# A change to a kernel

A Trainium2 kernel in raw Bass. Each change is traced through the code before it is run; then its result is given, and at the end why.

## The inputs

The reference program's inputs, by name, type and shape:

~~~text
x: float32 [50000, 64]
src: int32 [25000]
dst: int32 [25000]
edge_attr_2: float32 [25000, 2]
edge_attr_3: float32 [25000, 3]
L0_gnn_W1: float32 [25, 64, 64]
L0_gnn_root1: float32 [64, 64]
L0_gnn_bias1: float32 [64]
L0_gnn_W2: float32 [25, 64, 64]
L0_gnn_root2: float32 [64, 64]
L0_gnn_bias2: float32 [64]
L1_gnn_Wd1: float32 [3, 64]
L1_gnn_bd1: float32 [64]
L1_gnn_g1: float32 [64]
L1_gnn_b1: float32 [64]
L1_gnn_Wd2: float32 [64, 64]
L1_gnn_bd2: float32 [64]
L1_gnn_g2: float32 [64]
L1_gnn_b2: float32 [64]
L1_gnn_W1: float32 [64, 64]
L1_gnn_W2: float32 [64, 64]
L1_gnn_W3: float32 [64, 64]
~~~

## The kernel

This version passes the check below. Parts that the changes do not touch are left out, as marked.

~~~python
from contextlib import ExitStack
import concourse.bass as bass
from concourse import mybir
F32 = mybir.dt.float32
BF16 = mybir.dt.bfloat16
I32 = mybir.dt.int32
ALU = mybir.AluOpType
ACT = mybir.ActivationFunctionType
AX = mybir.AxisListType.X
P = 128
C = 64
K = 5
TPG = 4
EG = TPG * P
# ... lines 15 to 27 left out
class Group:
    def __init__(self, h, off):
        self.h, self.off = h, off
    def __add__(self, d):
        return Group(self.h, self.off + d)
    def __sub__(self, d):
        return Group(self.h, self.off - d)
    @property
    def parity(self):
        return self.off % 2
    def times(self, per, plus=0):
        if self.h is None:
            return per * self.off + plus
        return self.h * (UNROLL * per) + (per * self.off + plus)
    def slot(self, slots):
        return self.off % slots
    def uses(self, per, slots=2):
        fillings = per * (self.off // slots + 1)
        return fillings if self.h is None else self.h * (UNROLL // slots * per) + fillings
    def from_end(self, groups, per, plus=0):
        return self.h * (-UNROLL * per) + (per * (groups - 1 - self.off) + plus) if self.h is not None \
            else per * (groups - 1 - self.off) + plus
    def within(self, n, first=0):
        return self.h is not None or first <= self.off < n
class Steps:
    def __init__(self, sem, names):
        self.sem, self.names = sem, names.split()
    def at(self, g, name=None):
# ... lines 56 to 59 left out
def wait(eng, steps, g, name=None):
    value = steps.at(g, name)
    if not isinstance(value, int) or value > 0:
        eng.wait_ge(steps.sem, value)
def wait_fill(eng, sems, g, per):
    value = g.uses(per, len(sems))
    if not isinstance(value, int) or value > 0:
        eng.wait_ge(sems[g.slot(len(sems))], value)
def build(nc, a, out):
# ... lines 69 to 74 left out
    TILES = G * TPG
    MT = 2 * TPG
    MG = -(-TILES // MT)
# ... lines 78 to 83 left out
    with ExitStack() as ctx:
        def sb(name, shape, dt=F32):
            return ctx.enter_context(nc.sbuf_tensor(name, shape, dt))
        def sem(name):
            return ctx.enter_context(nc.semaphore(name))
# ... lines 89 to 101 left out
        ident = sb("ident", [P, P])
        zero = sb("zero", [P, U])
        pad16 = sb("pad16", [P, 2], BF16)
# ... lines 105 to 115 stand in the diff
        eps_col = sb("eps_col", [P, 1])
        Wqk = sb("Wqk", [P, 2, C])
        Wv = sb("Wv", [P, 2, C])
# ... lines 119 to 126 left out
        E3x = sb("E3x", [P, MG * MT, 4])
        DT = sb("DT", [P, MG * MT // 2, P])
# ... lines 129 to 131 left out
        class Arena:
            def __init__(self, start=0):
                self.at = start
            def take(self, shape, dt=F32):
                n = 1
                for d in shape[1:]:
                    n *= d
                words = n // 2 if dt == BF16 else n
                v = arena[0:shape[0], self.at:self.at + words]
                self.at += words
                assert self.at <= ARENA
                if dt != F32:
                    v = v.bitcast(dt)
                if len(shape) == 2:
                    return v
                if len(shape) == 3:
                    return v.rearrange("p (a b) -> p a b", a=shape[1])
                return v.rearrange("p (a b c) -> p a b c", a=shape[1], b=shape[2])
        first = Arena()
        rows_i = first.take([P, 4, 2 * P], I32)
        rows_f = first.take([P, 4, 2 * P])
        rows_r = first.take([P, 2, 2 * P], BF16)
        ends_r = first.take([P, 2 * P])
        begins_r = first.take([P, 2 * P])
        ea2 = first.take([P, 2, P * 2])
        ea3 = first.take([P, 2, P * 3])
        W4 = first.take([P, 4, C])
        squared = first.take([P, 4, C])
# ... lines 160 to 170 stand in the diff
        srow = [sb(f"srow{i}", [P, TPG, U]) for i in range(SLOTS)]
        lnc = sb("lnc", [P, 2 * TPG, C])
# ... lines 173 to 179 left out
        nx = [conv_mem.take([P, NPP, U]) for _ in (0, 1)]
        nt = [conv_mem.take([P, NPP, ROW]) for _ in (0, 1)]
        no = [conv_mem.take([P, NPP, U]) for _ in (0, 1)]
        nln, nq, nh = (conv_mem.take([P, NPP, C]) for _ in range(3))
        mlp_mem = Arena(conv_mem.at)
        V = conv_mem.take([P, TPG, K * C])
        ZT = [conv_mem.take([P, K, P]) for _ in (0, 1)]
        Z = [conv_mem.take([P, TPG // 2, K * P]) for _ in (0, 1)]
# ... lines 188 to 212 stand in the diff
        rec = [att_mem.take([P, TPG, C])]
        XT = [att_mem.take([P, EG]) for _ in (0, 1)]
        mx3 = [att_mem.take([P, MT * C]) for _ in (0, 1)]
        rec.append(att_mem.take([P, TPG, C]))
# ... lines 217 to 229 left out
        PREP = 10
        COLS = len(turns)
# ... lines 232 to 246 stand in the diff
        s_id = sem("ident_built")
        s_prep = sem("rows_prepared")
# ... lines 249 to 252 left out
        s_wc = sem("weights_centred")
# ... lines 254 to 258 left out
        def each(eng, step, before, after, n=G, ahead=2, first=0):
# ... lines 260 to 275 left out
        m1 = signals("mlp1", "turn turned")
        m2 = signals("mlp2", "first gelu product keep square var")
        m3 = signals("mlp3", "norm turn gelu")
        s_mvar, s_mroot = sem("mlp_variances"), sem("mlp_roots")
        def end_of(eng, steps_, n=G):
            eng.wait_ge(steps_.sem, n * len(steps_.names))
# ... lines 282 to 302 left out
        at = {
            "gathered": [sem(f"a_gathered_{i}") for i in range(SLOTS)], "scattered": [sem(f"a_scattered_{i}") for i in range(SLOTS)],
            "x1": steps("a_x1", "src dst"), "rstd": steps("a_rstd", "ln exp"),
            "bload": pair("a_bload"), "rload": pair("a_rload"), "cut": [sem(f"a_cut_{i}") for i in range(SLOTS)],
            "q": steps("a_q", "q1 q2"),
            "s1": steps("a_s1", "carry max rise"), "exp": steps("a_exp", "fall p gain d0"),
            "s2": steps("a_s2", "pv scan"), "rec": steps("a_rec", "ln exp"), "fin": steps("a_fin", "y out"),
# ... lines 310 to 314 left out
        def stores_done(eng, sems, per=16):
            for par in (0, 1):
                eng.wait_ge(sems[par], per * ((G + 1 - par) // 2))
        @block.sync
        def _(sp):
# ... lines 320 to 331 left out
            sp.wait_ge(s_mem, 3)
# ... lines 333 to 338 left out
            rows_of(2, 16, P, dst, -1)
            rows_of_rest(0, src)
# ... lines 341 to 351 stand in the diff
                sp.dma_start(d[P * P:TILES * P].rearrange("(t p) -> t p", p=P),
                             rows_r[0:ROWS1, k, P:2 * P]).then_inc(s_rst, 16)
            sp.dma_start(begins_d[TILES * P:TILES * P + 2].rearrange("(t p) -> t p", t=1), pad16[0:1, :]).then_inc(s_rst, 16)
            sp.dma_start(M2[0:1, :], zero[0:1, 0:C]).then_inc(s_m0, 16)
            def node_rows(view, g):
                if g.h is None and g.off == NGROUPS - 1:
# ... lines 358 to 367 left out
            sp.wait_ge(s_mem, 9)
# ... lines 369 to 395 left out
            def step2(g):
# ... lines 397 to 416 left out
                if (g - 1).within(G):
# ... lines 418 to 420 left out
                    sp.dma_start(MT2[:, bass.ds(n.from_end(G, EG), EG)], agg[n.parity]).then_inc(t["tstore"][n.parity], 16)
# ... lines 422 to 431 left out
            def step3(g):
                if (g + 2).within(G):
                    n = g + 2
                    wait(sp, at["full"], n - 2)
                    sp.sem_inc(sp_gate, 1)
                    sp.dma_start(runs[n.parity][:, :], MT2[:, bass.ds(n.times(EG), EG)]).then_inc(at["rload"][n.parity], 16)
                    wait(sp, at["s1"], n - SLOTS, "max")
# ... lines 439 to 450 left out
        def _(pool):
            pool.memset(ident[:, :], 0.0).then_inc(s_id, 1)
            pool.wait_ge(s_id, 1)
            pool.affine_select(out=ident[:, :], in_=ident[:, :], compare_op=ALU.not_equal, fill=1.0, base=0,
                               pattern=[[-1, P]], channel_multiplier=1).then_inc(s_id, 1)
            pool.iota(rowI[:, :], pattern=[[P, TILES]], base=1, channel_multiplier=1).then_inc(s_iota, 1)
            pool.wait_ge(s_mem, 7)
            pool.wait_ge(s_rows, ROW_LOADS)
            for i in (0, 1):
# ... lines 460 to 469 left out
                pool.dma_start(bias[i][:, :], a[f"L0_gnn_bias{i + 1}"].rearrange("(a c) -> a c", a=1)
                              .broadcast_to([P, C])).then_inc(s_w, 16)
            for q in (0, 1):
                pool.dma_start(Wqk[0:C, q, :], a["L1_gnn_W1"]).then_inc(s_w, 16)
                pool.dma_start(Wqk[C:P, q, :], a["L1_gnn_W2"]).then_inc(s_w, 16)
                pool.dma_start(Wv[C:P, q, :], a["L1_gnn_W3"]).then_inc(s_w, 16)
# ... lines 476 to 510 left out
            stores_done(pool, cs[1]["xstore"])
            t = cs[2]
            def step(g):
# ... lines 514 to 522 stand in the diff
                    pool.sem_inc(pool_gate, 1)
                    gather(n.slot(SLOTS), T1n, 0, ROW, t["gathered"])
                    gather(n.slot(SLOTS), T1n, 1, ROW, t["gathered"])
# ... lines 526 to 545 left out
        def _(act):
# ... lines 547 to 550 left out
            act.wait_ge(s_mem, 5)
            for buf, name in ((ea3, "edge_attr_3"), (ea2, "edge_attr_2")):
# ... lines 553 to 558 left out
                act.dma_start(buf[FULL1:FULL1 + 1, 1, 0:REST * v.shape[1]],
                              v[E - REST:E, :].rearrange("(t p) c -> t (p c)", t=1)).then_inc(s_rows, 16)
            act.wait_ge(s_mem, 7)
            for q in (0, 1):
                act.dma_start(Wd2[C * q:C * q + C, q, :], a["L1_gnn_Wd2"]).then_inc(s_mw, 16)
# ... lines 564 to 569 stand in the diff
                wait_fill(act, cs[1]["gathered"], g - 2, 16 * TPG)
                act.activation(gidx[g.parity][:, 0:TPG], back_tiles_of(srcI, g), ACT.Copy).then_inc(cs[1]["gidx"].sem, 1)
            def gidx2(g):
                wait_fill(act, cs[2]["gathered"], g - SLOTS, 32 * TPG)
                for k, t in ((0, srcI), (1, dstI)):
                    act.activation(gidx[g.slot(SLOTS)][:, k * TPG:(k + 1) * TPG], back_tiles_of(t, g), ACT.Copy)\
# ... lines 576 to 581 left out
            def hat_weights():
                act.wait_ge(s_hat, 2 * K)
                for A in (A0, A1):
                    act.activation(A[:, :, 0:K], A[:, :, 0:K], ACT.Relu, scale=-1.0, bias=knots[:, K:K + 1])\
                        .then_inc(s_hat, 1)
                act.wait_ge(s_hat, 2 * K + 2)
                act.activation(A0[:, :, K:KR], A0[:, :, 0:K - 1], ACT.Copy).then_inc(s_hat, 1)
# ... lines 589 to 591 left out
            act.dma_start(T1z[0], zero[0:ZP, :].unsqueeze(1).broadcast_to([ZP, N // ZP, U])).then_inc(s_zero, 16)
            act.wait_ge(s_col, ATTR_COLS)
# ... lines 594 to 602 stand in the diff
            def layer2(first, last):
                def gelu(n):
                    wait(act, m2["first"], Group(None, n))
                    wait(act, m2["product"], Group(None, n - 2))
                    act.activation(mg[n % 2], bank[n % 2][:, :], ACT.Gelu, scale=mcol["g1"][:, :],
                                   bias=mcol["b1"][:, :]).then_inc(m2["gelu"].sem, 1)
                gelu(first)
                for n in range(first, last):
                    if n + 1 < last:
                        gelu(n + 1)
                    if n == 1:
# ... lines 614 to 620 stand in the diff
            def conv(n):
                s = cs[n]
                def step(g):
                    def evacuate(g, j):
                        wait(act, s["turn"], g, f"t{j}")
                        first, chunks = (0, 2) if j % 2 == 0 else (2, 3)
                        act.activation(ZT[j // 2][:, first:first + chunks, :], bank[j % 2][:, 0:chunks * P], ACT.Relu)\
# ... lines 628 to 639 left out
                    if n == 2 and g.within(G):
                        wait(act, s["et"], g)
                        wait(act, s["er"], g - 1)
                        act.activation(ehT[:, :], bank[6][:, :], ACT.Relu).then_inc(s["ets"].sem, 1)
# ... lines 644 to 654 left out
                    if n == 1 and (g + 1).within(G):
                        wait(act, s["ncen"], g + 1)
                        wait(act, s["nvar"], g)
                        act.activation(nq[:, :, :], nln[:, :, :], ACT.Square).then_inc(s["nsq"].sem, 1)
                    if n == 1 and g.within(G):
                        wait(act, s["npe"], g, "nt")
                        act.activation(nhT[:, :], bank[6][:, :], ACT.Relu).then_inc(s["nts"].sem, 1)
                    if g.within(G):
                        evacuate(g, 3)
                    if n == 2 and g.within(G):
                        wait(act, s["npe"], g, "nt")
                        act.activation(nhT[:, :], bank[6][:, :], ACT.Relu).then_inc(s["nts"].sem, 1)
                    if n == 1 and ((g + 1).within(G) or (g + 2).within(G)):
                        wait(act, s["norm"], g + 2, "eps")
                        act.activation(jst[:, 4, :], jst[:, 2, :], ACT.Sqrt).then_inc(s["root"].sem, 1)
# ... lines 670 to 685 left out
            for g in (0, 1):
                wait_fill(act, cs[1]["gathered"], Group(None, G - 2 + g), 16 * TPG)
# ... lines 688 to 692 left out
            def copy_gidx(g):
                wait_fill(act, at["gathered"], g - SLOTS, 16 * TPG)
                act.activation(gidx[g.slot(SLOTS)][:, 0:TPG], tiles_of(idxI, g), ACT.Copy).then_inc(at["gidx"].sem, 1)
            for i in range(SLOTS):
                wait_fill(act, cs[2]["gathered"], Group(None, G - SLOTS + i), 32 * TPG)
# ... lines 698 to 702 left out
            def step(g):
                wait(act, m3["turn"], g)
                act.activation(DT[:, bass.ds(g.times(MT // 2), MT // 2), :],
                               bank[g.parity][:, :].rearrange("p (t e) -> p t e", e=P), ACT.Gelu,
                               scale=mcol["g2"][:, :], bias=mcol["b2"][:, :]).then_inc(m3["gelu"].sem, 1)
            each(act, step, 0, 0, MG)
            act.preload_act_table_set("natural_log_exp_and_others")
            def step(g):
                if (g - 1).within(G):
                    e = g - 1
                    wait_fill(act, at["scattered"], e - SLOTS, 16 * TPG)
                    act.activation(sidx[e.slot(SLOTS)][:, :], tiles_of(outI, e), ACT.Copy).then_inc(at["sidx"].sem, 1)
                if (g - 1).within(G):
# ... lines 716 to 720 left out
                    act.activation(rec[e.parity][:, :, :], rec[e.parity][:, :, :], ACT.Exp, scale=-1.0)\
                        .then_inc(at["rec"].sem, 1)
                if (g + 1).within(G):
                    e = g + 1
                    wait(act, at["xt"], e)
                    wait(act, at["ce"], e - 1)
                    act.activation(XR[:, :], bank[0][:, :], ACT.Copy).then_inc(at["xr"].sem, 1)
# ... lines 728 to 741 stand in the diff
                    wait(act, at["var"], e - 1)
                    act.activation(squares, bank[0][:, :], ACT.Square).then_inc(at["sq"].sem, 1)
                if (g + 1).within(G):
# ... lines 745 to 749 left out
                    act.activation(rstd[:, :], rstd[:, :], ACT.Exp, scale=-0.5).then_inc(at["rstd"].sem, 1)
            each(act, step, 3, 1, ahead=3)
        @block.tensor
        def _(pe):
            pe.wait_ge(s_id, 2)
            pe.wait_ge(s_prep, PREP)
            for n, (v, _) in enumerate(turns):
                if n >= 8:
                    pe.wait_ge(s_col, n - 7)
# ... lines 759 to 768 stand in the diff
                wait(pe, s["gelu"], g - 2)
                for q in range(MT // 2):
                    tr = pe.transpose(bank[g.parity][:, q * P:q * P + P], mx[g.parity][:, q * P:q * P + P],
                                      ident[:, :])
# ... lines 773 to 786 stand in the diff
                    if n + 1 < last:
                        layer1(n + 1)
                    wait(pe, m2["gelu"], Group(None, n))
                    wait(pe, m2["keep"], Group(None, n - 2))
                    for q in range(MT // 2):
# ... lines 792 to 799 stand in the diff
                def turn_z(g, j):
                    wait(pe, s["z"], g, f"z{j}")
# ... lines 802 to 806 left out
                    for c in range(chunks):
                        tr = pe.transpose(bank[j % 2][:, c * P:c * P + P],
                                          Z[g.parity][:, j // 2, (first + c) * P:(first + c + 1) * P], ident[:, :])
                    tr.then_inc(s["turn"].sem, 1)
# ... lines 811 to 825 left out
                def turn_messages(e):
# ... lines 827 to 829 left out
                    for j in range(TPG):
                        tr = pe.transpose(bank[4][0:C, j * P:j * P + P], msg[:, j, :], ident[:, :])
                    tr.then_inc(s["mt"].sem, 1)
                def turn_nodes(g):
# ... lines 834 to 839 left out
                    for q in range(4):
                        tr = pe.transpose(bank[6][:, q * P:q * P + P],
                                          nh[:, 2 * q:2 * q + 2, :].rearrange("p t c -> p (t c)"), ident[:, :])
                    tr.then_inc(s["npe"].sem, 1)
                def node_roots(g):
# ... lines 845 to 849 left out
                    for q in range(4):
                        mm = pe.matmul(bank[7][:, q * P:q * P + P], nhT[:, q * P:q * P + P], root[n - 1][:, :],
                                       start=True, stop=True)
                    mm.then_inc(s["npe"].sem, 1)
                def turn_ends(g):
# ... lines 855 to 857 left out
                    for j in range(TPG):
                        tr = pe.transpose(bank[6][:, j * P:j * P + P],
                                          (lnc, lnq)[g.parity][:, 2 * j:2 * j + 2, :].rearrange("p t c -> p (t c)"), ident[:, :])
                    tr.then_inc(s["et"].sem, 1)
                def end_roots(g):
                    wait(pe, s["ets"], g)
                    wait(pe, s["out"], g - 1, "acc")
                    for j in range(TPG):
                        mm = pe.matmul(bank[7][:, j * P:j * P + P], ehT[:, j * P:j * P + P], root[1][:, :],
                                       start=True, stop=True)
                    mm.then_inc(s["er"].sem, 1)
                def turn_back(e):
# ... lines 870 to 872 left out
                    for j in range(TPG):
                        tr = pe.transpose(bank[5][:, j * C:j * C + C], agg[e.parity][:, j * P:j * P + P],
                                          ident[0:C, 0:C])
                    tr.then_inc(s["at"].sem, 1)
# ... lines 877 to 908 left out
            def offsets(e, b, reader, name):
                wait(pe, at[reader], e - 2, name)
                pairs = DT[:, bass.ds(e.times(TPG // 2), TPG // 2), :]
                for j in (0, 1):
                    pe.matmul(bank[b + e.parity].rearrange("p (t h e) -> p h t e", h=2, e=P)[:, j],
                              spread[:, j, :], pairs, start=(j == 0), stop=False, skip_group_check=True)
            def step(g):
# ... lines 916 to 921 left out
                if (g + 1).within(G):
# ... lines 923 to 925 left out
                    pe.sem_inc(pe_gate, 1)
                    rows = x1[e.slot(SLOTS)].rearrange("p (t e) c -> p t (e c)", e=2)
# ... lines 928 to 934 stand in the diff
                    wait(pe, at["sq"], e)
                    wait(pe, at["rstd"], e - 1, "ln")
                    pe.sem_inc(pe_gate, 1)
                    pe.matmul(bank[7][:, :], means[:, :], squares, start=True, stop=True).then_inc(at["var"].sem, 1)
                if (g + 2).within(G):
                    e = g + 2
                    wait(pe, at["full"], e)
                    wait(pe, at["x1"], e - 1, "dst")
                    pe.sem_inc(pe_gate, 1)
                    for j in range(TPG):
                        tr = pe.transpose(bank[1][:, j * C:j * C + C], full[e.parity][:, j * P:j * P + P],
                                          ident[0:C, 0:C])
                    tr.then_inc(at["ft"].sem, 1)
                if g.within(G):
                    wait(pe, at["s2"], g, "scan")
                    wait(pe, at["fin"], g - 1, "y")
                    pe.sem_inc(pe_gate, 1)
                    for j in range(TPG):
                        tr = pe.transpose(bank[6][:, j * P:j * P + P], sums[g.parity][:, j * P:j * P + P],
                                          ident[:, :])
                    tr.then_inc(at["rt"].sem, 1)
            each(pe, step, 2, 0)
        @block.vector
        def _(dve):
# ... lines 959 to 962 left out
            V_.memset(rows_i[:, 0], 0).then_inc(s_mem, 1)
            V_.memset(rows_i[:, 1], int(SKIP)).then_inc(s_mem, 1)
# ... lines 965 to 972 stand in the diff
            V_.memset(knots[:, K:K + 1], 1.0)
            V_.memset(E3x[:, :, :], 1.0).then_inc(s_mem, 1)
            V_.memset(zero[:, :], 0.0).then_inc(s_mem, 1)
# ... lines 976 to 980 left out
            def centre_weights(n, w, p, b):
                total, mean = wsum[0:p, 0, 0:b], wsum[0:p, 1, 0:b]
                if n:
                    dve.wait_ge(s_wc, 3 * n)
                V_.tensor_reduce(total, w[:, :, :], AX, ALU.add).then_inc(s_wc, 1)
                dve.wait_ge(s_wc, 3 * n + 1)
                V_.tensor_scalar(mean, total, -1.0 / C, None, ALU.mult).then_inc(s_wc, 1)
                dve.wait_ge(s_wc, 3 * n + 2)
                V_.tensor_tensor(w[:, :, :], w[:, :, :], mean.unsqueeze(2).broadcast_to([p, b, C]), ALU.add)\
                    .then_inc(s_wc, 1)
            q_ = 0
            def form(ins):
                nonlocal q_
                ins.then_inc(s_quad, 1)
                q_ += 1
                return q_
# ... lines 997 to 999 left out
            dve.wait_ge(s_wc, 3)
            form(V_.tensor_tensor(squared, W4, W4, ALU.mult))
            for i, at_ in ((0, 0), (1, 3), (2, 5)):
                form(V_.tensor_tensor(crossed[:, at_:at_ + 3 - i, :], W4[:, i + 1:4, :],
                                      W4[:, i:i + 1, :].broadcast_to([P, 3 - i, C]), ALU.mult))
            dve.wait_ge(s_quad, q_)
            form(V_.tensor_reduce(own, squared, AX, ALU.add))
            form(V_.tensor_reduce(cross, crossed, AX, ALU.add))
            dve.wait_ge(s_quad, q_)
            form(V_.tensor_scalar(own, own, 1.0 / C, None, ALU.mult))
# ... lines 1010 to 1015 stand in the diff
            prep(V_.tensor_scalar(rows_f[:, 1], rows_i[:, 1], float(N - 1), None, ALU.min))
            prep(V_.tensor_tensor(begins_r, rows_i[:, 1], rows_i[:, 2], ALU.not_equal))
            dve.wait_ge(s_prep, n)
            prep(V_.tensor_scalar(rows_r[:, 0], begins_r, RESTART, None, ALU.mult))
            prep(V_.tensor_tensor(ends_r, rows_i[:, 1], rows_i[:, 3], ALU.is_equal))
            dve.wait_ge(s_prep, n)
            prep(V_.tensor_scalar(rows_r[:, 1], ends_r, -RESTART, RESTART, ALU.mult, ALU.add))
# ... lines 1023 to 1031 left out
            def keep_turned(first, last):
                for k in range(first, last):
                    dest = turns[k][1]
                    dve.wait_ge(s_tr, k + 1)
                    V_.tensor_copy(dest, bank[k % 8][:, 0:dest.shape[1]]).then_inc(s_col, 1)
            keep_turned(0, ATTR_COLS)
            dve.wait_ge(s_col, ATTR_COLS)
            dve.wait_ge(s_quad, q_)
# ... lines 1040 to 1044 left out
            for i, j in ((0, 1), (1, 2), (0, 2)):
                dve.wait_ge(s_quad, done[i])
                done[i] = form(V_.scalar_tensor_tensor(out=forms[i], in0=e3[j], scalar=coefficient(i, j), in1=forms[i],
                                                       op0=ALU.mult, op1=ALU.add))
            for i in (2, 1, 0):
                dve.wait_ge(s_quad, done[i])
                done[i] = form(V_.tensor_tensor(forms[i], forms[i], e3[i], ALU.mult))
            dve.wait_ge(s_quad, done[1])
            done[1] = form(V_.tensor_tensor(forms[1], forms[1], forms[2], ALU.add))
            dve.wait_ge(s_quad, done[1])
            done[0] = form(V_.tensor_tensor(forms[0], forms[0], forms[1], ALU.add))
# ... lines 1056 to 1068 stand in the diff
                return t.rearrange("p (t c) -> p t c", c=C)
            def roots(s, n):
                V_.tensor_scalar(mst[:, 1, :], mst[:, 0, :], 1.0 / C, EPS, ALU.mult, ALU.add).then_inc(s_mvar, 1)
                dve.wait_ge(s_mroot, n)
                V_.reciprocal(mst[:, 1, :], mst[:, 2, :]).then_inc(s_mem, 1)
                dve.wait_ge(s_mem, 8 + n)
            def norm(g, s, mx):
                wait(dve, s["turn"], g - 2)
                V_.tensor_tensor(as_chunk(mx[g.parity]), chunk_of(mc, g),
                                 mst[:, 1, bass.ds(g.times(MT), MT)].unsqueeze(2).broadcast_to([P, MT, C]),
# ... lines 1079 to 1087 stand in the diff
                dve.wait_ge(s_cm, 1)
                for q in (0, 1):
                    half = slice(q * C, q * C + C)
                    V_.memset(means[half, half], 1.0 / C).then_inc(s_cm, 1)
                dve.wait_ge(s_cm, 3)
                V_.tensor_tensor(centre[:, :], ident[:, :], means[:, :], ALU.subtract).then_inc(s_cm, 1)
                for q in (0, 1):
                    half = slice(q * C, q * C + C)
# ... lines 1096 to 1101 left out
                V_.memset(agg[1], 0.0).then_inc(s_mem, 1)
                V_.memset(jst[:, :, :], 1.0).then_inc(s_mem, 1)
                dve.wait_ge(s_mem, 9)
            set_up()
            def layer2(first, last):
# ... lines 1107 to 1119 stand in the diff
            layer2(*LAYER2[0])
            def conv(n):
# ... lines 1122 to 1136 left out
                def spread_z(g, j):
# ... lines 1138 to 1151 left out
                    V_.tensor_tensor(Z[g.parity][:, j // 2, at_:at_ + KO].rearrange("p (k c) -> p k c", c=C),
                                     row.broadcast_to([P, K, C]),
                                     w.unsqueeze(2).broadcast_to([P, K, C]), ALU.mult).then_inc(s["z"].sem, 1)
                def scan(g):
# ... lines 1156 to 1164 left out
                def weigh(g, j):
                    wait(dve, s["prod"], g, f"m{j}")
                    wait(dve, s["comb"], g - 1, "msg")
                    V_.tensor_tensor(V[:, j].rearrange("p (k o) -> p k o", o=C),
                                     bank[2 + j % 2][:, 0:KO].rearrange("p (k o) -> p k o", o=C),
                                     A1[:, bass.ds(g.from_end(G, TPG, j), 1), :].rearrange("p t k -> p (t k)")
                                     .unsqueeze(2).broadcast_to([P, K, C]), ALU.mult).then_inc(s["comb"].sem, 1)
# ... lines 1172 to 1196 left out
                def node_out(g):
# ... lines 1198 to 1201 left out
                    if n == 2:
                        V_.tensor_tensor(o, r, nt[g.parity][:, :, 2 * U:2 * U + C], ALU.add).then_inc(s["out"].sem, 1)
# ... lines 1204 to 1217 left out
                def sums(g):
# ... lines 1219 to 1322 left out
            V_.memset(held[1][:, EG:EG + 1], RESTART).then_inc(s_mem, 1)
            V_.memset(full[1][:, EG - 1:EG], 0.0).then_inc(s_mem, 1)
            V_.memset(sums[1][:, EG - 1:EG], 0.0).then_inc(s_mem, 1)
            dve.wait_ge(s_mem, 13)
            s1, s2, fin = at["s1"], at["s2"], at["fin"]
            def hold_full(g):
# ... lines 1329 to 1331 left out
                wait(dve, at["full"], g - 1)
                V_.tensor_tensor_scan(full[g.parity][:, :], begins_cut[g.slot(SLOTS)][0:C, 0:EG], runs[g.parity][:, :],
                                      full[1 - g.parity][:, EG - 1:EG], ALU.add, ALU.max).then_inc(at["full"].sem, 1)
            def x1_ends(g):
                wait_fill(dve, at["gathered"], g, 16 * TPG)
                wait_fill(dve, at["bload"], g, 16)
                X = x1[g.slot(SLOTS)].rearrange("p (t e) c -> p t e c", e=2)
# ... lines 1339 to 1342 left out
                V_.tensor_tensor(X[:, :, 0, :], bank[1][:, 0:TPG * C].rearrange("p (t c) -> p t c", c=C),
                                 b2[g.parity][:, :, C:2 * C], ALU.add).then_inc(at["x1"].sem, 1)
            def normalise(g):
                wait(dve, at["rstd"], g, "exp")
                wait(dve, at["q"], g - 2, "q2")
                V_.scalar_tensor_tensor(out=XT[g.parity][:, :], in0=bank[0][:, :], scalar=0.0, in1=rstd[:, :],
                                        op0=ALU.max, op1=ALU.mult).then_inc(at["xts"].sem, 1)
            def next_cut(g):
                return begins_cut[g.slot(SLOTS)][:, 1:EG + 1]
            def running_max(g):
                now, before = held[g.parity], held[1 - g.parity]
                wait(dve, s1, g - 1, "rise")
                V_.tensor_copy(now[:, 0:1], before[:, EG:EG + 1]).then_inc(s1.sem, 1)
                wait(dve, s1, g, "carry")
                wait(dve, at["q"], g, "q1")
                V_.tensor_tensor_scan(now[:, 1:EG + 1], bank[2 + g.parity][:, :], next_cut(g), now[:, 0:1],
# ... lines 1359 to 1366 stand in the diff
                wait(dve, at["q"], g, "q2")
                V_.tensor_tensor(pp[C:P, :], pp[C:P, :], bank[4 + g.parity][C:P, :], ALU.mult).then_inc(s2.sem, 1)
            def running_sums(g):
# ... lines 1370 to 1376 stand in the diff
                r = rec[g.parity]
                V_.tensor_tensor(r[:, :, :], r[:, :, :], output[:, :, 1, :], ALU.mult).then_inc(fin.sem, 1)
                wait(dve, fin, g, "y")
                wait_fill(dve, at["scattered"], g - SLOTS, 16 * TPG)
                V_.tensor_tensor(srow[g.slot(SLOTS)][:, :, 0:C], r[:, :, :],
                                 x1[g.slot(SLOTS)].rearrange("p (t e) c -> p t e c", e=2)[:, :, 0, :], ALU.add)\
# ... lines 1383 to 1403 left out
def kernel(**inputs):
# ... lines 1405 to 1414 left out
    shape = arrays["in_x_dram"].shape
# ... lines 1416 to 1419 left out
~~~

## The check

Each version is built for the chip and then run in the instruction-level simulator with its race detector on. The run must end, and the outputs must be finite and agree with the reference within bounds. A version can fail by a data race, a semaphore race, a deadlock, NaN or inf, wrong values, a read of memory that it has not written, or a refusal by the build. The simulator fills memory that was never written with NaN and refuses most reads of bytes that still belong to an earlier tile. The race detector takes semaphore waits and drains, with what follows from them, as order. Queue order serves between TensorE's matmuls and transposes, except in the row-tile case below; on another engine it does not order a compute instruction's write after an earlier compute instruction's read, whatever the distance. It also counts as data races, when nothing orders them, two engines on one PSUM bank and 32-partition quadrant, reads included; two matmuls from different row tiles of one tiling mode into one bank and quadrant; and two Pool instructions in which different Q7 cores both read or both write the same 16 partitions, the cores being counted from each operand's start partition. A wait on an engine's compute instruction covers its earlier compute instructions. Most reads of SBUF or PSUM bytes last written under another tensor's name are refused, padding included.

## Change 1, to the kernel above

~~~diff
--- before.py
+++ after.py
@@ -105,11 +105,10 @@
         Wk = [sb(f"Wk{i}", [P, KC, K, C]) for i in (1, 2)]
         root = [sb(f"rootpair{i}", [P, P]) for i in (1, 2)]
         bias = [sb(f"bias{i}r", [P, C]) for i in (1, 2)]
-        Wd1 = sb("Wd1blocks", [4 * MT, MT, C])
         Wd2 = sb("Wd2blocks", [P, 2, C])
-        bd2 = sb("bd2r", [P, 2, C])
+        bd2 = sb("bd2r", [P, 4, C])
         mcol = {n: sb(f"{n}c", [P, 1]) for n in ("g1", "b1", "g2", "b2")}
-        wsum = sb("wsum", [P, 2, MT])
+        wsum = sb("wsum", [P, 2, 4])
         spread = sb("spread", [P, 2, P])
         centre = sb("centre", [P, P])
         means = sb("means", [P, P])
@@ -160,11 +159,12 @@
         crossed = first.take([P, 6, C])
         quad = first.take([P, 4 + 6])
         forms = [first.take([P, MG * MT]) for _ in range(3)]
+        first_sel = first.take([P, 4]), first.take([P, P // 4])
+        own_row = first.take([P, C])
         vcol = sb("vcol", [P, 2, TILES])
         knots = sb("knots", [P, K + 1])
         mc = DT.rearrange("p t e -> p (t e)").rearrange("p (t c) -> p t c", c=C)
         mst = sb("mst", [P, 3, MG * MT])
-        e3last = sb("e3last", [4 * MT, P])
         gath = [sb(f"gath{i}", [P, TPG, 2, ROW]) for i in range(SLOTS)]
         gidx = [sb(f"gidx{i}", [P, 2 * TPG], I32) for i in range(SLOTS)]
         sidx = [sb(f"sidx{i}", [P, TPG], I32) for i in range(SLOTS)]
@@ -188,25 +188,28 @@
         agg = [conv_mem.take([C, EG]) for _ in (0, 1)]
         ehT = conv_mem.take([P, 4 * P])
         be = [conv_mem.take([P, TPG, 2 * C]) for _ in (0, 1)]
-        assert first.at <= mlp_mem.at and MG % 4 == 1
+        assert first.at <= mlp_mem.at and MG == 25
         mg = [mlp_mem.take([P, MT * C]) for _ in (0, 1)]
         mq = [lnc, lnq]
-        QUADS = MG // 4
-        def e3T(q):
-            if q == QUADS:
-                return e3last[:, :]
-            half = QUADS // 2
-            return gath[2 + q // half].rearrange("p t e c -> p (t e c)")[0:4 * MT, q % half * 4 * P:(q % half + 1) * 4 * P]
+        BT = P // 4
+        spare = [gath[i].rearrange("p t e c -> p (t e c)") for i in (2, 3)]
+        Wd1 = [spare[i][:, 0:BT // 2 * C].rearrange("p (t c) -> p t c", c=C) for i in (0, 1)]
+        e3T = [spare[0][:, BT // 2 * C:BT // 2 * C + 4 * P], spare[1][:, BT // 2 * C:BT // 2 * C + 3 * P]]
+        def weights_of(r):
+            return Wd1[r // (BT // 4)][:, r % (BT // 4) * 2:r % (BT // 4) * 2 + 2, :].rearrange("p t c -> p (t c)")
         def pairs_of_set(t, n):
-            if n == MG - 1:
-                return t[:, 4 * n:4 * n + 4]
-            return t[:, 0:16 * QUADS].rearrange("p (Q i q) e -> p Q i q e", i=4, q=4)[:, n // 4, :, n % 4]
+            per = BT // 2
+            if n < per:
+                return t[:, 0:4 * per].rearrange("p (b r) e -> p b r e", b=4)[:, :, n]
+            if n < MG - 1:
+                return t[:, 4 * per:6 * per].rearrange("p (b w r) e -> p b w (r e)", b=2, r=2)[:, :, n - per]
+            return t[:, 6 * per:6 * per + 4]
         att_mem = Arena()
         x1 = [att_mem.take([P, 2 * TPG, C]) for _ in range(SLOTS)]
         b2 = [att_mem.take([P, TPG, 2 * C]) for _ in (0, 1)]
         runs = [att_mem.take([C, EG]) for _ in (0, 1)]
         XR, rstd = (att_mem.take([P, EG]) for _ in (0, 1))
-        pp, d0, rise = (att_mem.take([P, EG]) for _ in range(3))
+        pp = att_mem.take([P, EG])
         full = [att_mem.take([C, EG]) for _ in (0, 1)]
         held = [att_mem.take([P, EG + 1]) for _ in (0, 1)]
         sums = [att_mem.take([P, EG]) for _ in (0, 1)]
@@ -232,15 +235,15 @@
         EVEN1 = FULL1 - FULL1 % 16
         EVENP = P - 16
         ROW_LOADS = 16 * (6 * 4 + 2)
-        MLP_WEIGHTS = 16 * (2 + 2 + 2 * len(mcol))
+        MLP_WEIGHTS = 16 * (2 + 4 + 2 * len(mcol))
         WEIGHTS = 16 * (2 * (K + 4) + 6)
         bank = [ctx.enter_context(nc.psum_tensor(f"bank{i}", [P, 512], F32)) for i in range(8)]
         output = bank[6][:, :].rearrange("p (t h c) -> p t h c", h=2, c=C)
         s_mem = sem("memsets")
         s_rows = sem("rows_loaded")
-        s_w1 = sem("Wd1_loaded")
         s_w4 = sem("Wd1_rows_loaded")
         s_quad = sem("quadratic_form")
+        s_w1 = sem("Wd1_blocks_made")
         s_e3 = sem("attributes_scaled")
         s_mw = sem("mlp_weights_loaded")
         s_w = sem("weights_loaded")
@@ -341,11 +344,6 @@
             rows_of_rest(1, dst)
             rows_of_rest(2, dst, -1)
             rows_of_rest(3, dst, 1)
-            sp.wait_ge(s_mem, 7)
-            for j in range(MT):
-                sp.dma_start(Wd1[4 * j:4 * j + 3, j, :], a["L1_gnn_Wd1"]).then_inc(s_w1, 16)
-                sp.dma_start(Wd1[4 * j + 3:4 * j + 4, j, :], a["L1_gnn_bd1"].rearrange("(a c) -> a c", a=1))\
-                    .then_inc(s_w1, 16)
             sp.wait_ge(s_prep, PREP)
             for k, d in ((0, begins_d), (1, ends_d)):
                 sp.dma_start(d[0:P * P].rearrange("(t p) -> t p", p=P), rows_r[:, k, 0:P]).then_inc(s_rst, 16)
@@ -514,9 +512,7 @@
                 n = g + 3
                 if n.within(G):
                     wait(pool, t["gidx"], n, "dst")
-                    if n.h is None and n.off == 2:
-                        pool.wait_ge(m2["first"].sem, MG // 2)
-                    if n.h is None and n.off == 3:
+                    if n.h is None and n.off in (2, 3):
                         pool.wait_ge(m2["first"].sem, MG)
                     wait(pool, t["base"], n - SLOTS, "acc")
                     wait(pool, t["idx"], n - SLOTS)
@@ -564,6 +560,7 @@
                 for n, t in mcol.items():
                     act.dma_start(t[C * q:C * q + C, :], a[f"L1_gnn_{n}"].rearrange("(c a) -> c a", a=1))\
                         .then_inc(s_mw, 16)
+            for q in range(4):
                 act.dma_start(bd2[:, q, :], a["L1_gnn_bd2"].rearrange("(a c) -> a c", a=1).broadcast_to([P, C]))\
                     .then_inc(s_mw, 16)
             def gidx1(g):
@@ -594,9 +591,12 @@
             hat_distances()
             act.wait_ge(s_mvar, 1)
             act.activation(mst[:, 2, :], mst[:, 1, :], ACT.Sqrt).then_inc(s_mroot, 1)
-            for q in range(QUADS + 1):
+            for q in (0, 1):
                 act.wait_ge(m1["turn"].sem, q + 1)
-                act.activation(e3T(q), bank[q][0:4 * MT, 0:e3T(q).shape[1]], ACT.Copy).then_inc(m1["turned"].sem, 1)
+                full = (4 - 2 * q) * P
+                act.activation(e3T[q][:, 0:full], bank[4 + q][:, 0:full], ACT.Copy).then_inc(m1["turned"].sem, 1)
+            act.activation(e3T[1][0:4 * MT, full:full + P], bank[5][0:4 * MT, full:full + P], ACT.Copy)\
+                .then_inc(m1["turned"].sem, 1)
             act.wait_ge(s_col, COLS)
             for g in (0, 1):
                 gidx1(Group(None, g))
@@ -614,7 +614,8 @@
                         hat_weights()
                     wait(act, m2["keep"], Group(None, n))
                     wait(act, m2["var"], Group(None, n - 2))
-                    act.activation(mq[n % 2].rearrange("p (i t) c -> p i (t c)", t=2), pairs_of_set(DT, n), ACT.Square)\
+                    kept = pairs_of_set(DT, n)
+                    act.activation(mq[n % 2].rearrange("p (i t) c -> p i (t c)", i=kept.shape[1]), kept, ACT.Square)\
                         .then_inc(m2["square"].sem, 1)
             act.wait_ge(s_mw, MLP_WEIGHTS)
             layer2(*LAYER2[0])
@@ -728,14 +729,15 @@
                 if (g + 3).within(G, SLOTS):
                     copy_gidx(g + 3)
                 if g.within(G):
+                    rise = decay = bank[2 + g.parity]
                     wait(act, at["s1"], g, "rise")
                     wait(act, at["s2"], g - 1, "scan")
                     act.activation(pp[:, :], rise[:, :], ACT.Relu, scale=-1.0).then_inc(at["exp"].sem, 1)
                     wait(act, at["exp"], g, "fall")
                     act.activation(pp[:, :], pp[:, :], ACT.Exp, scale=-1.0).then_inc(at["exp"].sem, 1)
-                    act.activation(d0[:, :], rise[:, :], ACT.Relu).then_inc(at["exp"].sem, 1)
+                    act.activation(decay[:, :], rise[:, :], ACT.Relu).then_inc(at["exp"].sem, 1)
                     wait(act, at["exp"], g, "gain")
-                    act.activation(d0[:, :], d0[:, :], ACT.Exp, scale=-1.0).then_inc(at["exp"].sem, 1)
+                    act.activation(decay[:, :], decay[:, :], ACT.Exp, scale=-1.0).then_inc(at["exp"].sem, 1)
                 if (g + 1).within(G):
                     e = g + 1
                     wait(act, at["ce"], e)
@@ -759,10 +761,11 @@
                 pe.transpose(bank[n % 8][:, 0:P], v, ident[:, :]).then_inc(s_tr, 1)
             pe.wait_ge(s_col, COLS)
             pe.wait_ge(s_e3, 2)
-            for c in range(MG):
-                tr = pe.transpose(bank[c // 4][0:4 * MT, c % 4 * P:c % 4 * P + P],
-                                  E3x[:, c * MT:c * MT + MT, :].rearrange("p t c -> p (t c)"), ident[:, :])
-                if c % 4 == 3 or c == MG - 1:
+            for b in range(7):
+                width = min(BT, MG * MT - b * BT) * 4
+                tr = pe.transpose(bank[4 + b // 4][0:width, b % 4 * P:b % 4 * P + P],
+                                  E3x[:, b * BT:b * BT + width // 4, :].rearrange("p t c -> p (t c)"), ident[:, :])
+                if b in (3, 6):
                     tr.then_inc(m1["turn"].sem, 1)
             def turn_chunk(g, s, mx):
                 wait(pe, s["norm"], g)
@@ -773,14 +776,23 @@
                 tr.then_inc(s["turn"].sem, 1)
             def layer2(first, last):
                 def layer1(n):
-                    wait(pe, m1["turned"], Group(None, n // 4))
+                    per = BT // 2
+                    out_ = bank[n % 2]
                     wait(pe, m2["gelu"], Group(None, n - 2))
-                    weights = [Wd1[:, 2 * q:2 * q + 2, :].rearrange("k t c -> k (t c)") for q in range(4)]
-                    if n < MG - 1:
-                        mm = pe.matmul(bank[n % 2][:, :], weights[n % 4], e3T(n // 4), start=True, stop=True)
+                    if n < per:
+                        pe.wait_ge(m1["turned"].sem, 1)
+                        mm = pe.matmul(out_[:, :], weights_of(n), e3T[0], start=True, stop=True)
+                    elif n < MG - 1:
+                        pe.wait_ge(m1["turned"].sem, 2)
+                        for u in (0, 1):
+                            mm = pe.matmul(out_.rearrange("p (b u e) -> p b u e", b=2, u=2)[:, :, u],
+                                           weights_of(2 * (n - per) + u), e3T[1][:, 0:2 * P].rearrange("p (b e) -> p b e", b=2),
+                                           start=True, stop=True)
                     else:
-                        for q in range(4):
-                            mm = pe.matmul(bank[n % 2][:, q * P:q * P + P], weights[q], e3T(QUADS), start=True, stop=True)
+                        pe.wait_ge(m1["turned"].sem, 3)
+                        for r in range(4):
+                            mm = pe.matmul(out_[:, r * P:r * P + P], weights_of(r)[0:4 * MT], e3T[1][0:4 * MT, 2 * P:3 * P],
+                                           start=True, stop=True)
                     mm.then_inc(m2["first"].sem, 1)
                 layer1(first)
                 for n in range(first, last):
@@ -792,8 +804,8 @@
                         mm = pe.matmul(bank[2 + n % 2][:, q * P:q * P + P], mg[n % 2][:, q * P:q * P + P],
                                        Wd2[:, :, :].rearrange("k t c -> k (t c)"), start=True, stop=True)
                     mm.then_inc(m2["product"].sem, 1)
-            end_of(pe, m1["turned"], QUADS + 1)
-            pe.wait_ge(s_wc, 9)
+            pe.wait_ge(s_w1, 2)
+            pe.wait_ge(s_wc, 6)
             layer2(*LAYER2[0])
             def conv(n):
                 s = cs[n]
@@ -928,7 +940,7 @@
                     for j in range(TPG):
                         tr = pe.transpose(bank[0][:, j * P:j * P + P], rows[:, j], ident[:, :])
                     tr.then_inc(at["xt"].sem, 1)
-                    offsets(e, 2, "s1", "rise")
+                    offsets(e, 2, "s2", "scan")
                     wait(pe, at["xr"], e)
                     pe.matmul(bank[0][:, :], centre[:, :], XR[:, :], start=True, stop=True).then_inc(at["ce"].sem, 1)
                     offsets(e, 4, "s2", "pv")
@@ -965,8 +977,7 @@
             V_.memset(rows_i[:, 2:4], -1).then_inc(s_mem, 1)
             V_.memset(ea2[:, :, :], 0.0).then_inc(s_mem, 1)
             V_.memset(ea3[:, :, :], 0.0).then_inc(s_mem, 1)
-            for t in (root[0][:, :], root[1][:, :],
-                      Wd1[:, :, :], Wd2[:, :, :], Wv[:, :, :], spread[:, :, :]):
+            for t in (root[0][:, :], root[1][:, :], Wd2[:, :, :], Wv[:, :, :], spread[:, :, :]):
                 V_.memset(t, 0.0)
             for k in range(K):
                 V_.memset(knots[:, k:k + 1], -float(k))
@@ -1010,6 +1021,14 @@
             form(V_.tensor_scalar(cross, cross, 2.0 / C, None, ALU.mult))
             dve.wait_ge(s_quad, q_)
             form(V_.tensor_scalar(own[:, 3:4], own[:, 3:4], EPS, None, ALU.add))
+            dve.wait_ge(s_id, 2)
+            picked, in_tile = first_sel
+            form(V_.tensor_reduce(picked, ident.rearrange("p (t k) -> p k t", k=4), AX, ALU.add))
+            form(V_.tensor_reduce(in_tile, ident.rearrange("p (t k) -> p t k", k=4), AX, ALU.add))
+            dve.wait_ge(s_quad, q_)
+            form(V_.tensor_tensor(squared, W4, picked.unsqueeze(2).broadcast_to([P, 4, C]), ALU.mult))
+            dve.wait_ge(s_quad, q_)
+            form(V_.tensor_reduce(own_row, squared.rearrange("p k c -> p c k"), AX, ALU.add))
             dve.wait_ge(s_rows, ROW_LOADS)
             dve.wait_ge(s_mem, 7)
             prep(V_.tensor_copy(rows_f[:, 0], rows_i[:, 0]))
@@ -1056,13 +1075,15 @@
             dve.wait_ge(s_quad, done[0])
             V_.tensor_scalar(mst[:, 1, :], forms[0], own[:, 3:4], EPS, ALU.add, ALU.max).then_inc(s_mvar, 1)
             keep_turned(ATTR_COLS, COLS)
+            for i in (0, 1):
+                V_.tensor_tensor(Wd1[i], own_row.unsqueeze(1).broadcast_to([P, BT // 2, C]),
+                                 in_tile[:, i * (BT // 2):(i + 1) * (BT // 2)].unsqueeze(2).broadcast_to([P, BT // 2, C]),
+                                 ALU.mult).then_inc(s_w1, 1)
             dve.wait_ge(s_mroot, 1)
             V_.reciprocal(mst[:, 1, :], mst[:, 2, :]).then_inc(s_e3, 1)
             dve.wait_ge(s_e3, 1)
             V_.tensor_tensor(E3x[:, :, :], E3x[:, :, :], mst[:, 1, :].unsqueeze(2).broadcast_to([P, MG * MT, 4]), ALU.mult)\
                 .then_inc(s_e3, 1)
-            dve.wait_ge(s_w1, 16 * 2 * MT)
-            centre_weights(1, Wd1, 4 * MT, MT)
             def chunk_of(t, g):
                 return t[:, bass.ds(g.times(MT), MT), :]
             def as_chunk(t):
@@ -1079,9 +1100,9 @@
                                  ALU.mult).then_inc(s["norm"].sem, 1)
             def set_up():
                 dve.wait_ge(s_mw, MLP_WEIGHTS)
-                centre_weights(2, Wd2, P, 2)
-                centre_weights(3, bd2, P, 2)
-                dve.wait_ge(s_wc, 12)
+                centre_weights(1, Wd2, P, 2)
+                centre_weights(2, bd2, P, 4)
+                dve.wait_ge(s_wc, 9)
                 dve.wait_ge(s_id, 2)
                 V_.memset(eps_col[:, :], EPS)
                 V_.memset(means[:, :], 0.0).then_inc(s_cm, 1)
@@ -1107,13 +1128,16 @@
                 def var(n):
                     wait(dve, m2["square"], Group(None, n))
                     v = mst[:, 0, :].rearrange("p (r t) -> p r t", t=2)
-                    V_.tensor_reduce(pairs_of_set(v, n), mq[n % 2].rearrange("p (i t) c -> p i t c", t=2), AX, ALU.add)\
+                    sums_ = pairs_of_set(v, n)
+                    V_.tensor_reduce(sums_, mq[n % 2].rearrange("p (i t) c -> p i t c", i=sums_.shape[1]), AX, ALU.add)\
                         .then_inc(m2["var"].sem, 1)
                 for n in range(first, last):
                     wait(dve, m2["product"], Group(None, n))
-                    V_.tensor_tensor(pairs_of_set(DT, n), bank[2 + n % 2].rearrange("p (i e) -> p i e", e=P),
-                                     bd2.rearrange("p t c -> p (t c)").unsqueeze(1).broadcast_to([P, 4, P]), ALU.add)\
-                        .then_inc(m2["keep"].sem, 1)
+                    kept = pairs_of_set(DT, n)
+                    runs_, width = kept.shape[1:]
+                    V_.tensor_tensor(kept, bank[2 + n % 2].rearrange("p (i e) -> p i e", e=width),
+                                     bd2.rearrange("p t c -> p (t c)")[:, 0:width].unsqueeze(1).broadcast_to([P, runs_, width]),
+                                     ALU.add).then_inc(m2["keep"].sem, 1)
                     if n > first:
                         var(n - 1)
                 var(last - 1)
@@ -1359,8 +1383,7 @@
                                       ALU.max, ALU.add).then_inc(s1.sem, 1)
             def above_held(g):
                 wait(dve, s1, g, "max")
-                wait(dve, at["exp"], g - 1, "gain")
-                V_.tensor_tensor(rise[:, :], bank[2 + g.parity][:, :], held[g.parity][:, 0:EG], ALU.subtract)\
+                V_.tensor_tensor(bank[2 + g.parity][:, :], bank[2 + g.parity][:, :], held[g.parity][:, 0:EG], ALU.subtract)\
                     .then_inc(s1.sem, 1)
             def weigh_values(g):
                 wait(dve, at["exp"], g, "p")
@@ -1370,7 +1393,7 @@
                 wait(dve, s2, g, "pv")
                 wait(dve, at["exp"], g, "d0")
                 wait(dve, at["rt"], g - 2)
-                V_.tensor_tensor_scan(sums[g.parity][:, :], d0[:, :], pp[:, :], sums[1 - g.parity][:, EG - 1:EG],
+                V_.tensor_tensor_scan(sums[g.parity][:, :], bank[2 + g.parity][:, :], pp[:, :], sums[1 - g.parity][:, EG - 1:EG],
                                       ALU.mult, ALU.add).then_inc(s2.sem, 1)
             def finish(g):
                 wait(dve, at["rec"], g, "exp")
~~~

### Trace

Step 1, the hunks in order.
- Hunk 1: drops `Wd1` as its own tensor, widens `bd2` to [P,4,C], cuts `wsum` to [P,2,4].
- Hunk 2: adds `first_sel` ([P,4] and [P,32]) and `own_row` [P,C] in the `first` arena; drops `e3last`.
- Hunk 3: places `Wd1` and `e3T` in gath[2] and gath[3]; new `pairs_of_set`; `d0` and `rise` leave att_mem.
- Hunk 4: MLP_WEIGHTS 16*(2+4+8); `s_w1` counts blocks made on Vector.
- Hunk 5: SP loses the wait on s_mem 7 and the Wd1 loads.
- Hunk 6: Pool waits for `first` = MG at n.off 2 and 3.
- Hunk 7: bd2 is loaded four times.
- Hunks 8 and 9: ACT copies banks 4 and 5 to e3T; the square uses the new set shapes.
- Hunk 10: rise and decay live in bank[2 + g.parity].
- Hunks 11 to 13: PE makes seven wide transposes, a new layer1, new waits s_w1 2 and s_wc 6.
- Hunk 14: offsets(e, 2) waits for s2 "scan".
- Hunks 15 to 19: Vector loses the Wd1 memset, gains the selector reduces and Wd1 products, renumbers centre_weights, uses new shapes in var and keep.
- Hunks 21 and 22: above_held writes PSUM in place; the running-sum scan reads the bank.

Step 2, spare space. MG = 25, BT = 32, so spare[0] takes 16*64 + 512 = 1536 words and spare[1] takes 1024 + 384 = 1408. The old e3T took 3*4*128 = 1536 words of each of these tensors. Both fit.

Step 3, which tiles does each set cover? E3x has 200 tiles. Blocks 0 to 5 hold 32 tiles each, width 128; block 6 has min(32, 200-192)*4 = 32. Set n = 0 takes pairs 0, 16, 32, 48; set 15 takes 15, 31, 47, 63. Set 16 uses weights r = 0 and 1 on blocks 4 and 5, with output column b*256 + u*128 + e; its kept view is pairs 64,65 and 80,81, shape [P,2,256], which agrees. Set 23 ends at pairs 79 and 95. Set 24 uses pairs 96 to 99 with 32 rows of e3T[1][.., 256:384]. All 100 pairs are covered once.

Step 4, the ACT copies. `full = (4 - 2 * q) * P` is 512, then 256. Block 6 goes to bank 4 + 6//4 = 5 at column 256, and the third copy reads bank[5][0:32, 256:384]. m1 "turn" reaches 2 and "turned" reaches 3, which match the waits 1, 2, 3 in layer1. No unwritten partition is read. The name `full` also shadows the tile list inside the ACT function; the printed ACT lines never use the tiles, and some ACT lines are left out.

Step 5, counters. W4 is centred as 0, then Wd2 as 1 and bd2 as 2: s_wc ends at 9. PE's 6 covers Wd2 and Vector's 9 covers bd2. wsum needs at most 4 columns. s_mw receives 2 + 8 + 4 increments of 16, equal to the constant.

Step 6, does SP still know that `zero` is written? It waits for s_prep at PREP. Vector issues its preps only after `dve.wait_ge(s_mem, 7)`, and zero's memset is the seventh increment (three rows_i, ea2, ea3, E3x, zero). That order follows through the semaphore.

Step 7, the new selector lines on Vector. `dve.wait_ge(s_id, 2)` orders them after Pool's ident. The first is `tensor_reduce(picked, ident.rearrange("p (t k) -> p k t", k=4), AX, ALU.add)`: input [128,4,32], reduced over the innermost 32, result [128,4]. picked is [128,4]; picked[p,k] is 1 where p % 4 == k, as own_row needs.

Step 8, the second reduce. Its line is `tensor_reduce(in_tile, ident.rearrange("p (t k) -> p k t", k=4), AX, ALU.add)`. The input is again [128,4,32] and again reduces over the 32 tiles to [128,4]. But in_tile is `first.take([P, P // 4])`, which is [128,32]. Do the uses need 32? Wd1 reads in_tile[:, 0:16] and in_tile[:, 16:32], so yes: in_tile[p,t] must mark p // 4 == t, a sum over k. With k kept and t reduced there are 4 results per partition for 32 destination elements. Every other printed reduce has an output of exactly its input's shape without the last dim, for instance `total` [p,b] from [p,b,C]. No later line reshapes this one. The Trainium skill's page on DVE scalar operands and write accounting says that writes must match the destination pattern exactly, and that a program writing fewer hangs. So the operand pair is illegal whoever meets it first; a shape check at build is the natural first place.

Step 9, remaining selector work. squared is rewritten after a wait on s_quad that covers its earlier reader. The product with picked and the sum over k give W4's row p % 4. Those operands are sound.

Step 10, Pool's gathers into gath[2] and gath[3]. Both wait for m2 "first" = 25, after the last layer1 matmul has read Wd1 and e3T. Conv 1 waits on `gathered` in two slots, so it appears to use gath[0] and gath[1]; its gather lines are left out.

Step 11, attention in PSUM. above_held reads one PSUM input and the SBUF `held`, after "max"; the scan takes the bank and SBUF pp. On ACT, "fall" reads the bank and the in-place Relu comes after a wait on "fall"; the Exp waits for "gain". Vector's scan waits for "d0". PE refills bank 2 + parity only after the "scan" of e-2, and the other parity is the other bank. pp stays guarded by the "scan" of g-1. No conflict appears here.

Step 12, weighing. Layout, counters, reuse of gath and PSUM hand-overs close. The one certain fault is the reduce to in_tile with four results against thirty-two elements. It is met while instructions are made, before any schedule matters, so a refusal by the build is forecast. Were no shape check made, a hang or wrong values would follow instead.

Verdict before the run: the build refuses it (chance of passing: 4 in 100).

### Result

The version passed the check. It also gave the right result on a Trainium2 chip.

## Why change 1 passed

A near version failed with a data race:

~~~text
PsumBankConflict: PSUM bank conflict (core 0): PE WRITE(bank1) and the earlier Activation READ(bank1) both use PSUM bank 1, partitions 0-31, and nothing orders them: the earlier instruction is Activation instruction #39 and engine PE is only synchronized with Activation instructions through #37.
Prior Instruction I-2014 : ACT Activation out=[dt.float32@gath3_set+1280:[[1632, 32], [1, 128]]] in=[dt.float32@bank1_set+256:[[512, 32], [1, 128]], 0, 1, 0] func=ActivationFunctionType.Copy  update:S[mlp1_turned]++1
[cut]
~~~

From that version to this one:

~~~diff
--- before.py
+++ after.py
@@ -595,6 +595,6 @@
                 act.wait_ge(m1["turn"].sem, q + 1)
                 full = (4 - 2 * q) * P
-                act.activation(e3T[q][:, 0:full], bank[q][:, 0:full], ACT.Copy).then_inc(m1["turned"].sem, 1)
-            act.activation(e3T[1][0:4 * MT, full:full + P], bank[1][0:4 * MT, full:full + P], ACT.Copy)\
+                act.activation(e3T[q][:, 0:full], bank[4 + q][:, 0:full], ACT.Copy).then_inc(m1["turned"].sem, 1)
+            act.activation(e3T[1][0:4 * MT, full:full + P], bank[5][0:4 * MT, full:full + P], ACT.Copy)\
                 .then_inc(m1["turned"].sem, 1)
             act.wait_ge(s_col, COLS)
@@ -764,5 +764,5 @@
             for b in range(7):
                 width = min(BT, MG * MT - b * BT) * 4
-                tr = pe.transpose(bank[b // 4][0:width, b % 4 * P:b % 4 * P + P],
+                tr = pe.transpose(bank[4 + b // 4][0:width, b % 4 * P:b % 4 * P + P],
                                   E3x[:, b * BT:b * BT + width // 4, :].rearrange("p t c -> p (t c)"), ident[:, :])
                 if b in (3, 6):
~~~

The easiest place to break is PSUM reuse once `end_of(pe, m1["turned"], QUADS + 1)` is gone. Of ACT's three copies, the first weight matmuls now wait only for the first, by `m1["turned"]` 1, since sets 0 to 15 read `e3T[0]` alone; the waits on `s_w1` and `s_wc` count Vector's work. `layer1(0)` and `layer1(1)` write banks 0 and 1.

In the near version the transposes used banks 0 and 1. `layer1(1)` wrote bank 1 while ACT copies two and three might still read it. The message has PE synchronised through #37, likely the first copy. #39 is the third, with input `bank1_set+256` and update `mlp1_turned`. The message does not print the PE instruction; it is likely `layer1(1)`.

Here `bank[4 + b // 4]` and the copies from `bank[4 + q]` and `bank[5]` keep those reads off banks 0 to 3, the only banks of `layer2`. Before any layer-2 product PE executes `wait(pe, m2["gelu"], Group(None, n))`. The Gelu follows all three copies on ACT, and by the check's rule a wait on an engine's compute instruction covers its earlier compute instructions. Later PE users of banks 4 and 5 are therefore ordered. `pe.wait_ge(s_col, COLS)` orders the transposes after Vector's earlier reads.

The rule, one PSUM bank and quadrant, comes from the check and the PSUM skill page. The near version on a chip: not run.

The trace in hindsight. Step 8 failed by misquoting. The printed line is `tensor_reduce(in_tile, ident.rearrange("p (t k) -> p t k", k=4), AX, ALU.add)`: its input is [128,32,4], the reduction is over k, and 32 results fill `first.take([P, P // 4])`. Step 8 carried the `p k t` pattern of the `picked` line over to this one, then called the pair illegal. Rereading the hunk would have closed it, so step 12's "one certain fault" does not exist, and the passing version has no such mismatch.

Step 4 checked extents and counts of the copies from banks 4 and 5, but not who writes those banks next or what the removed `end_of` had protected. Step 12's "PSUM hand-overs close" thus had no basis for these banks. Step 1 also speaks of hunks 21 and 22, while the change has 21.

To carry over. When one wait for all PSUM copies is split into per-consumer waits, check for each early matmul both that its operand is ready and that its output bank has no copy still reading it. Before a shape fault is called certain, recopy the access pattern from the printed line.
